# A change to a kernel

A Trainium2 kernel in Tile for eight cores. Each change is traced through the code before it is run; then its result is given, and at the end why.

## The inputs

From the reference program:

~~~python
kernel_name = 'mk_perceiver_d1_seqx_r2_007a16'
~~~

The reference program's inputs, by name, type and shape, before any split over the cores:

~~~text
x: bfloat16 [2, 512, 512]
ctx_768: bfloat16 [2, 8192, 384]
L0_xattn_Wq: bfloat16 [512, 512]
L0_xattn_bq: bfloat16 [512]
L0_xattn_Wk: bfloat16 [512, 384]
L0_xattn_bk: bfloat16 [512]
L0_xattn_Wv: bfloat16 [512, 384]
L0_xattn_bv: bfloat16 [512]
L0_xattn_Wo: bfloat16 [512, 512]
L0_xattn_bo: bfloat16 [512]
L0_attn_w_q: bfloat16 [512, 512]
L0_attn_w_k: bfloat16 [512, 512]
L0_attn_w_v: bfloat16 [512, 512]
L0_attn_g_q: bfloat16 [32]
L0_attn_g_k: bfloat16 [32]
L0_attn_w_o: bfloat16 [512, 512]
L0_attn_b_o: bfloat16 [512]
L0_attn_gamma: bfloat16 [512]
L0_attn_beta: bfloat16 [512]
L0_ffn_w1: bfloat16 [2048, 512]
L0_ffn_conv_w: bfloat16 [2048, 1, 3]
L0_ffn_conv_b: bfloat16 [2048]
L0_ffn_w2: bfloat16 [512, 2048]
~~~

## The kernel

This version passes the check below. Parts that the changes do not touch are left out, as marked.

~~~python
import numpy as np
import ml_dtypes
import concourse.bass as bass
from concourse import mybir
F32 = mybir.dt.float32
BF = mybir.dt.bfloat16
I32 = mybir.dt.int32
A = mybir.AluOpType
AF = mybir.ActivationFunctionType
AX = mybir.AxisListType
G8 = [list(range(8))]
MAGIC = 12582912.0
R = 66
# ... lines 14 to 30 left out
class K:
    def __init__(self, tc, ins, outs):
        self.tc, self.nc, self.ins, self.out = tc, tc.nc, ins, outs[0]
# ... lines 34 to 36 left out
    def rsqrt_dve(self, x, p, n, tag, steps=3):
        nc, sm = self.nc, self.small
        y = sm.tile([128, n], F32, tag=tag + "y", name=tag + "y")
        a = sm.tile([128, n], F32, tag=tag + "a", name=tag + "a")
        nc.vector.tensor_single_scalar(a[:p].bitcast(I32), x.bitcast(I32), 1, op=A.logical_shift_right)
        nc.vector.tensor_scalar(y[:p].bitcast(I32), a[:p].bitcast(I32), -1.0, float(0x5F3759DF), op0=A.mult, op1=A.add)
        for _ in range(steps):
            nc.vector.tensor_tensor(a[:p], y[:p], y[:p], op=A.mult)
            nc.vector.scalar_tensor_tensor(a[:p], a[:p], -0.5, x, op0=A.mult, op1=A.mult)
            nc.vector.scalar_tensor_tensor(y[:p], a[:p], 1.5, y[:p], op0=A.add, op1=A.mult)
        return y
    def allgather(self, out, in_, pat, stream, sizes=None):
        with self.tc.collective(replica_groups=G8, shared_outs=[out], sems=1, stream=stream) as cc:
            (r,) = cc.sems
            inc = cc.remote_dma_broadcast_einops(out, in_, remote_sem=r, repeat=pat, sizes=sizes)
            cc.wait_inc(r, inc, acquire=[out])
    def reduce_scatter(self, out, in_, pat, stream):
        with self.tc.collective(replica_groups=G8, shared_outs=[out], shared_ins=[in_], sems=1, stream=stream) as cc:
            (r,) = cc.sems
            inc = cc.remote_dma_broadcast_einops(out, in_, remote_sem=r, reduce=pat, op=A.add)
            cc.wait_inc(r, inc, acquire=[out], acquire_for_writing=[in_])
    def misc(self, shape, dt=F32):
        return self.ps_misc.tile(shape, dt, tag="misc", name="misc")
    def ring(self, shape, dt=F32):
        return self.ps_ring.tile(shape, dt, tag="ring", name="ring")
    def load(self):
        nc, w, ins = self.nc, self.w, self.ins
        pid = nc.sync.partition_id()
        bf = ml_dtypes.bfloat16
        self.ones = w.tile([128, 128], BF, name="ones")
        nc.vector.memset(self.ones[:], 1.0)
        self.busy = self.work.tile([128, 512], BF, tag="fu", name="busy")
        nc.vector.memset(self.busy[:], 0.0)
        self.ln8 = w.tile([128, 1], F32, name="ln8")
# ... lines 71 to 76 stand in the diff
        self.ident = w.tile([128, 128], BF, name="ident")
        tab = nc.inline_tensor(np.eye(128).astype(bf), name="ident_tab")
        nc.gpsimd.dma_start(out=self.ident[:], in_=tab[:, :])
        self.vec = w.tile([30, 128], BF, name="vec")
        for i, n in enumerate(("L0_xattn_bq", "L0_xattn_bk")):
            nc.gpsimd.dma_start(out=self.vec[8 * i:8 * i + 8, :].rearrange("p (a i) -> p a i", a=2),
                                in_=ins[n][:].rearrange("(p i) -> p i", i=64).unsqueeze(1).to_broadcast([8, 2, 64]))
        for i, n in enumerate(("L0_xattn_bv", "L0_attn_beta", "L0_attn_gamma")):
            nc.gpsimd.dma_start(out=self.vec[16 + 4 * i:20 + 4 * i, :], in_=ins[n][:].rearrange("(t p) -> t p", p=128))
        for i, n in enumerate(("L0_attn_g_q", "L0_attn_g_k")):
            nc.gpsimd.dma_start(out=self.vec[28 + i:29 + i, :].rearrange("p (a i) -> p a i", a=4),
                                in_=ins[n][:].unsqueeze(0).unsqueeze(0).to_broadcast([1, 4, 32]))
        def tr(name, src, rows, cols):
            t = w.tile([128, cols // 128, rows], BF, tag=name, name=name)
            nc.sync.dma_start_transpose(out=t[:], in_=src)
            return t
        wk, wq = ins["L0_xattn_Wk"], ins["L0_xattn_Wq"]
        self.wkT = [None, None]
        self.wqT = [None, None]
        self.ctxT = [[None, None], [None, None]]
        ctx = lambda b, c: tr(f"ctxT{b}{c}", ins["ctx_768"][b, c * 512:(c + 1) * 512, :], 512, 384)
        self.wkT[0] = tr("wk0", wk[0:128, :], 128, 384)
# ... lines 99 to 101 left out
        xo = self.work.tile([128, 512], BF, tag="fu", name="xo")
# ... lines 103 to 106 left out
        self.wkT[1] = tr("wk1", wk[128:512, :], 384, 384)
        self.wqT[1] = tr("wq1", wq[128:512, :], 384, 512)
        self.bqr = w.tile([1, 512], BF, name="bqr")
        nc.scalar.dma_start(out=self.bqr[:], in_=ins["L0_xattn_bq"][:].unsqueeze(0))
# ... lines 111 to 114 left out
        self.woT = tr("wo", ins["L0_xattn_Wo"][:, :], 512, 512)
        self.cwr = w.tile([16, 384], BF, name="cwr")
        nc.sync.dma_start(out=self.cwr[:], in_=ins["L0_ffn_conv_w"][:, :, :].rearrange("(i p) o t -> i (p o t)", p=128))
        def rows(name, n):
            t = w.tile([R, n], BF, name=name + "r")
            nc.sync.dma_start(out=t[:], in_=ins[name][:].unsqueeze(0).to_broadcast([R, n]))
            return t
        self.bo_r = rows("L0_xattn_bo", 512)
        self.abo_r = rows("L0_attn_b_o", 512)
        self.xr = []
        for b in range(2):
# ... lines 126 to 129 left out
            self.xr.append(t)
        self.aw = {}
        for n in ("w_q", "w_k", "w_v", "w_o"):
            t = w.tile([128, 4, 512], BF, name="a" + n)
            nc.sync.dma_start(out=t[:], in_=ins["L0_attn_" + n][:, :].rearrange("(t p) d -> p t d", p=128))
            self.aw[n] = t
# ... lines 136 to 138 left out
        stab = nc.inline_tensor(np.repeat(np.eye(16), 64, axis=1).reshape(16, 16, 64).astype(bf), name="sel_tab")
        nc.sync.dma_start(out=self.sel[:], in_=stab[:, :, :])
        self.bones = w.tile([128, 128], BF, name="bones")
        btab = nc.inline_tensor(np.kron(np.eye(4), np.ones((32, 32))).astype(bf), name="bones_tab")
# ... lines 143 to 152 left out
            nc.gpsimd.memset(t[:, :, 64:66], 1.0)
        self.mhalf = w.tile([128, 32], F32, name="mhalf")
        nc.gpsimd.memset(self.mhalf[:], -0.5)
        self.ones_f = w.tile([128, 128], F32, name="onesf")
        nc.gpsimd.memset(self.ones_f[:], 1.0)
        self.tbias = w.tile([128, 1], F32, name="tbias")
        nc.gpsimd.memset(self.tbias[:], -0.27 * 15.0)
    def vectors(self):
        nc, w = self.nc, self.w
        ps = self.ps_acc.tile([128, 30], BF, tag="acc", name="acc")
        nc.tensor.transpose(ps[:], self.vec[:], self.ident[:30, :30])
        self.cols = w.tile([128, 30], F32, name="cols")
        nc.vector.tensor_copy(self.cols[:], ps[:])
        self.bq, self.bk = self.cols[:, 0:8], self.cols[:, 8:16]
        self.bv_c, self.beta_c, self.gamma_f = self.cols[:, 16:20], self.cols[:, 20:24], self.cols[:, 24:28]
    def lnorm(self, x, xn, n, tag, first=False):
        nc, sm = self.nc, self.small
        st = sm.tile([128, n, 6], F32, tag=tag + "st", name=tag + "st")
        mv = sm.tile([128, n, 2], F32, tag=tag + "mv", name=tag + "mv")
        for t in range(n):
            nc.vector.bn_stats(out=st[:, t, :], in_=x[:, t, :])
# ... lines 174 to 181 stand in the diff
            rs = self.rsqrt_dve(ve[:], 128, n, tag)
        for t in range(n):
            nc.vector.tensor_scalar(xn[:, t, :], x[:, t, :], mv[:, t, 0:1], rs[:, t:t + 1], op0=A.subtract, op1=A.mult)
    def start(self):
        nc = self.nc
        xn = self.work.tile([128, 4, 512], BF, tag="t4b", name="xn")
        idle = self.misc([128, 512])
        def warm(n):
            for _ in range(n):
# ... lines 191 to 198 stand in the diff
            ps = self.ring([128, 4, 128], BF)
            for k in range(4):
                nc.tensor.transpose(ps[:, k, :], xn[:, t, k * 128:(k + 1) * 128], self.ident[:])
            (nc.scalar.copy if t == 1 else nc.vector.tensor_copy)(xnT[:, :, t * 128:(t + 1) * 128], ps[:])
        self.xnT = xnT
        run = lambda job: [None for _ in job]
        run(self.kpair(0, 0, act=True))
        run(self.qpair(0, 0, act=True, ps=self.ps_acc.tile([128, 512], F32, tag="acc", name="acc")))
        self.fill(0)
        run(self.kpair(0, 1))
        self.fill(1)
        run(self.qpair(0, 1))
    def wq(self, k, c0, c1):
        return self.wqT[0][:, k, c0:c1] if c1 <= 128 else self.wqT[1][:, k, c0 - 128:c1 - 128]
    def qpair(self, b, p, act=False, ps=None):
        nc = self.nc
        ps = self.misc([128, 512]) if ps is None else ps
        for k in range(4):
            for g in range(4):
                h = p * 64 + 32 * (g % 2)
                nc.tensor.matmul(ps[32 * g:32 * g + 32, :], lhsT=self.wq(k, h, h + 32), rhs=self.xnT[:, k, :],
# ... lines 220 to 223 left out
        if act:
            nc.scalar.activation(q[:], ps[:], AF.Identity, bias=self.bq[:, p:p + 1])
        else:
            nc.vector.tensor_scalar(q[:], ps[:], self.bq[:, p:p + 1], None, op0=A.add)
        self.qT[b][p] = [q, q]
    def lnown(self):
        nc, sm = self.nc, self.small
        x = self.xo
        self.xon = self.work.tile([128, 512], BF, tag="xn1", name="xon")
        st = sm.tile([128, 6], F32, name="lost")
        mv = sm.tile([128, 2], F32, name="lomv")
        rs = sm.tile([128, 1], F32, name="lors")
        nc.vector.bn_stats(out=st[:], in_=x[:])
        yield
        nc.vector.bn_aggr(out=mv[:], in_=st[:])
        nc.vector.tensor_scalar(mv[:, 1:2], mv[:, 1:2], 1e-5, None, op0=A.add)
        self.rsqrt(rs[:], mv[:, 1:2], 1)
        yield
        nc.vector.tensor_scalar(self.xon[:], x[:], mv[:, 0:1], rs[:], op0=A.subtract, op1=A.mult)
        yield
    def qown(self):
        nc = self.nc
        xn = self.xon
        ps = self.misc([128, 4, 128], BF)
        for k in range(4):
            nc.tensor.transpose(ps[:, k, :], xn[:, k * 128:(k + 1) * 128], self.ident[:])
        self.xoT = self.work.tile([128, 4, 128], BF, tag="y", name="xoT")
# ... lines 251 to 253 left out
    def qgather(self):
        nc, w = self.nc, self.work
        ps = self.misc([128, 4, 2, 64])
        for g in range(4):
            o = ps[:, g, :, :].rearrange("p b q -> p (b q)")
            nc.tensor.matmul(o, lhsT=self.bqr[0:1, g * 128:(g + 1) * 128], rhs=self.ones[0:1, :], start=True, stop=False)
# ... lines 260 to 263 left out
        for b, g0 in ((0, 2), (1, 0)):
# ... lines 265 to 270 left out
            self.allgather(qa[:], qs[:].rearrange("p s t c -> p (s t) c"), "R p t c -> S p t R c", "q")
            for p in range(2 * g0, 8):
                slot = [(0 if c == p % 2 else n) + p // 2 - g0 for c in range(2)]
                self.qT[b][p] = [qa[:, i, :, :].rearrange("p r c -> p (r c)") for i in slot]
    def wk(self, k, c0, c1):
        return self.wkT[0][:, k, c0:c1] if c1 <= 128 else self.wkT[1][:, k, c0 - 128:c1 - 128]
    def kpair(self, b, p, act=False, ps=None):
        nc = self.nc
        ps = self.misc([128, 512]) if ps is None else ps
        for k in range(3):
            for g in range(4):
                h = p * 64 + 32 * (g % 2)
                nc.tensor.matmul(ps[32 * g:32 * g + 32, :], lhsT=self.wk(k, h, h + 32),
# ... lines 284 to 287 left out
        if act:
            nc.scalar.activation(t[:], ps[:], AF.Identity, bias=self.bk[:, p:p + 1])
        else:
            nc.vector.tensor_scalar(t[:], ps[:], self.bk[:, p:p + 1], None, op0=A.add)
        self.kT[b][p] = t
    def vchunk(self, b, half, j):
        nc = self.nc
        ps = self.misc([128, 2, 256])
# ... lines 296 to 312 left out
    def fill(self, u):
        nc = self.nc
        b, p, j = u // 32, (u // 4) % 8, u % 4
        sp = [self.ring([128, 2, 512]) for _ in range(2)]
        for c in range(2):
            for h in range(2):
                r = 64 * c + 32 * h
                nc.tensor.matmul(sp[c][:, h, :], lhsT=self.kT[b][p][r:r + 32, j * 128:(j + 1) * 128],
                                 rhs=self.qT[b][p][c][r:r + 32, :], start=True, stop=True)
        out = []
        for c in range(2):
            e = self.pp.tile([128, 2, 512], BF, tag="p", name="p")
            nc.scalar.activation(e[:], sp[c][:], AF.Exp, scale=float(1.0 / np.sqrt(32.0)))
            out.append(e)
        self.es[u] = out
    def pv(self, u):
        nc = self.nc
        b, p, j = u // 32, (u // 4) % 8, u % 4
        es = self.es.pop(u)
        half, o = p // 4, (p % 4) * 64
        if j == 0:
            self.acc = self.ps_acc.tile([128, 512], F32, tag="acc", name="acc")
        acc = self.acc
        v = self.v[b][half][j]
        for c in range(2):
            fst, lst = (j == 0 and c == 0), (j == 3 and c == 1)
            for h in range(2):
                nc.tensor.matmul(acc[32 * h:32 * h + 32, :], lhsT=v[:, c, o + 32 * h:o + 32 * h + 32], rhs=es[c][:, h, :],
                                 start=fst, stop=lst)
                nc.tensor.matmul(acc[64 + 32 * h:96 + 32 * h, :], lhsT=self.ones[:, 0:32], rhs=es[c][:, h, :],
                                 start=fst, stop=lst)
        if j == 3:
            self.evict(b, p)
    def evict(self, b, p):
        nc = self.nc
        if p == 0:
            self.oT[b] = self.work.tile([128, 4, R], BF, tag=f"oT{b}", name="oT")
        s = self.send[p % 2]
        nc.vector.tensor_copy(s[:, :, 0:64], self.acc[:].rearrange("p (s q) -> p s q", s=8))
        nc.gpsimd.tensor_copy(s[:, 1:8, 64], s[:, 0:7, 63])
        nc.gpsimd.tensor_copy(s[:, 0:7, 65], s[:, 1:8, 0])
        rq = self.sendp.tile([128, R], F32, tag="rq", name="rq")
        self.reduce_scatter(rq[:], s[:], "R p S f -> S p f", "rs")
        r = (p % 2) * 64
        def divide():
# ... lines 358 to 364 stand in the diff
        raws = [self.w1raw[:].rearrange("p a b -> p (a b)"), self.w2raw[:].rearrange("p a b -> p (a b)")]
        for i in range(2):
            for h in range(2):
                nc.vector.tensor_reduce(ws[:, i, h:h + 1], raws[i][:, 512 * h:512 * h + 512], axis=AX.X, op=A.add,
                                        apply_absolute_value=True)
                yield i + h == 2
        wall = sm.tile([128, 8, 4], F32, name="wall")
        self.allgather(wall[:], ws[:].rearrange("p a b -> p (a b)"), "R p f -> S p R f", "prep")
        self.perm = w.tile([R, R], BF, name="perm")
        nc.vector.tensor_copy(self.perm[:], self.perm_f[:])
        ps = self.misc([128, 3, 16], BF)
        for t in range(3):
            nc.tensor.transpose(ps[:, t, :], self.cwr[:, t::3], self.ident[:16, :16])
        self.cwf = w.tile([128, 3, 16], F32, name="cwf")
        nc.vector.tensor_copy(self.cwf[:], ps[:])
        yield
        yield True
        ps = self.misc([128, 32])
        nc.tensor.matmul(ps[:], lhsT=self.ones_f[:], rhs=wall[:].rearrange("p r f -> p (r f)"), start=True, stop=True)
        g = w.tile([128, 2], F32, name="g")
        for i in range(2):
            nc.vector.tensor_reduce(g[:, i:i + 1], ps[:].rearrange("p (r a f) -> p a r f", a=2, f=2)[:, i], axis=AX.XY, op=A.add)
# ... lines 387 to 391 left out
        for i in range(2):
            for h in range(2):
                f = raws[i][:, 512 * h:512 * h + 512]
                neg = self.work.tile([128, 512], BF, tag="vs", name="neg")
# ... lines 396 to 400 left out
        self.w2T = w.tile([128, 2, 2, 8, 256], BF, name="w2T")
        def pieces():
            for k in range(4):
                yield self.w1T[:, k], self.w1raw[:, k, :]
            for i in range(2):
                for c in range(2):
                    yield self.w2T[:, i, c], self.w2raw[:, i, c * 256:c * 256 + 256]
# ... lines 408 to 411 left out
        bvb = self.work.tile([128, 4, R], BF, tag="fT", name="bvb")
        nc.vector.tensor_copy(bvb[:], self.bv_c.unsqueeze(2).to_broadcast([128, 4, R]))
        self.gqblk = w.tile([128, 128], BF, name="gqblk")
        nc.vector.tensor_scalar(self.gqblk[:], self.bones[:], self.cols[:, 28:29], None, op0=A.mult)
        self.gksel = w.tile([128, 4], BF, name="gksel")
        nc.vector.tensor_scalar(self.gksel[:], self.bones[:, 0::32], self.cols[:, 29:30], None, op0=A.mult)
        for n in ("w_q", "w_k"):
            yield True
            ps = self.misc([1, 512])
            for k in range(4):
                nc.tensor.matmul(ps[:], lhsT=bb[:, k:k + 1], rhs=self.aw[n][:, k, :], start=(k == 0), stop=(k == 3))
            br = w.tile([1, 512], BF, name="br" + n)
            nc.vector.tensor_copy(br[:], ps[:])
            self.brow[n] = br
            self.allgather(*next(pieces), "R p c -> S p R c", "prep")
            t = self.aw[n]
            for k in range(4):
                nc.vector.tensor_scalar(t[:, k, :], t[:, k, :], self.gamma_f[:, k:k + 1], None, op0=A.mult)
        yield True
        ps = self.misc([R, 512])
        for k in range(4):
            nc.tensor.matmul(ps[:], lhsT=bvb[:, k, :], rhs=self.woT[:, k, :], start=(k == 0), stop=(k == 3))
        bo = self.work.tile([R, 512], F32, tag="x2", name="bo")
        nc.vector.tensor_tensor(bo[:], ps[:], self.bo_r[:], op=A.add)
        self.xres = []
        for b in range(2):
            t = w.tile([R, 512], F32, name=f"xres{b}")
            nc.gpsimd.tensor_tensor(t[:], bo[:], self.xr[b][:], op=A.add)
            self.xres.append(t)
        yield
# ... lines 442 to 448 stand in the diff
                    self.allgather(*piece, "R p c -> S p R c", "prep")
            yield
    def bank(self, shape, dt=F32):
        if not self.tail:
            return self.misc(shape, dt)
        return self.ring(shape, dt)
    def warm(self, n):
# ... lines 456 to 465 stand in the diff
            self.rsqrt(out, x, n)
    def transposed(self, src, n, name, ident=None):
        nc = self.nc
        ps = self.bank([128, 4, n], BF)
        for k in range(4):
            nc.tensor.transpose(ps[:, k, :], src[0:n, k * 128:(k + 1) * 128], self.ident[:n, :n] if ident is None else ident)
# ... lines 472 to 477 stand in the diff
                self.nc.tensor.matmul(ps[:, g, :], lhsT=vall[:, kt, g * 128:(g + 1) * 128], rhs=self.ones[:, 0:R],
                                      start=(g == 0 and kt == 0), stop=False, skip_group_check=True)
    def gated(self, ps, vall, tt, kt):
        for g in range(4):
            for r in range(4):
                h = 4 * g + r
                self.nc.tensor.matmul(ps[32 * r:32 * r + 32, g, :], lhsT=vall[:, kt, h * 32:h * 32 + 32], rhs=tt[kt][:, r, g, :],
# ... lines 485 to 494 stand in the diff
        st = sm.tile([R, 6], F32, tag="s1st", name="s1st")
        mv = sm.tile([R, 2], F32, tag="s1mv", name="s1mv")
        nc.vector.bn_stats(out=st[:], in_=x1[:])
        nc.vector.bn_aggr(out=mv[:], in_=st[:])
        ve = sm.tile([R, 2], F32, tag="s1ve", name="s1ve")
        nc.vector.tensor_scalar(ve[:, 0:1], mv[:, 1:2], 1.0 + 1e-5, 1e-10, op0=A.mult, op1=A.add)
# ... lines 501 to 506 stand in the diff
        nc.gpsimd.tensor_tensor(un[:], ve[:, 0:1], r1[:, 0:1], op=A.mult)
        nc.gpsimd.tensor_tensor(un[:], un[:], r1[:, 1:2], op=A.mult)
        self.warm(9)
        yield 2
        xT = self.transposed(xn, R, "xT")
        yield 1
        def projT(n):
            ps = self.bank([128, 4, R])
            for g in range(4):
                nc.tensor.matmul(ps[:, g, :], lhsT=self.brow[n][0:1, g * 128:(g + 1) * 128], rhs=self.ones[0:1, 0:R],
                                 start=(g == 0), stop=False, skip_group_check=True)
            for g in range(4):
                for k in range(4):
                    nc.tensor.matmul(ps[:, g, :], lhsT=self.aw[n][:, k, g * 128:(g + 1) * 128], rhs=xT[:, k, :],
                                     start=False, stop=(g == 3 and k == 3), skip_group_check=True)
            return ps
        ksend = wk.tile([128, 4, 64], BF, tag="ksend", name="ksend")
        qT = wk.tile([128, 4, R], BF, tag="qT", name="qT")
# ... lines 525 to 615 stand in the diff
            t = ttall[:, kt]
            for rr in range(2):
                sp = self.ring([128, 2, 512])
                for r in range(2):
                    row = 32 * (2 * rr + r)
                    for c in range(4):
                        nc.tensor.matmul(sp[:, r, c * R:(c + 1) * R],
                                         lhsT=kall[row:row + 32, c, :, :].rearrange("p a b -> p (a b)")[:, kt::4],
                                         rhs=qT[row:row + 32, c, :], start=True, stop=True)
# ... lines 625 to 647 stand in the diff
        yield 1
        ps = self.bank([R, 512])
# ... lines 650 to 656 stand in the diff
        nc.vector.bn_aggr(out=mv[:], in_=st[:])
        ve = sm.tile([R, 1], F32, tag="s3ve", name="s3ve")
# ... lines 659 to 674 stand in the diff
        gs = sm.tile([R, 1], F32, tag="gs", name="gs")
        nc.vector.tensor_tensor(gs[:], mx[:], self.g[:R, 0:1], op=A.mult)
        dgx = sm.tile([R, R], F32, tag="dgx", name="dgx")
        nc.vector.tensor_scalar(dgx[:], self.perm_f[:], gs[:], None, op0=A.mult)
# ... lines 679 to 686 stand in the diff
        nc.tensor.matmul(ps[:], lhsT=self.ones_f[:R, :], rhs=dgx[:], start=True, stop=True)
        sxb = sm.tile([128, R], F32, tag="sxb", name="sxb")
        nc.vector.tensor_copy(sxb[:], ps[:])
        yield 1
        hT = wk.tile([128, 16, R], BF, tag="hT", name="hT")
        for lo, hi in ((0, 6), (6, 11), (11, 16)):
            ps = self.bank([128, hi - lo, R])
            for i in range(lo, hi):
                for k in range(4):
                    nc.tensor.matmul(ps[:, i - lo, :], lhsT=self.w1T[:, k, i // 2, (i % 2) * 128:(i % 2) * 128 + 128],
                                     rhs=xqT[:, k, :], start=(k == 0), stop=(k == 3))
            nc.vector.tensor_tensor(hT[:, lo:hi, :], ps[:], sxb[:].unsqueeze(1).to_broadcast([128, hi - lo, R]), op=A.mult)
            yield 1
# ... lines 700 to 705 stand in the diff
            for ii in range(8):
                i = hb * 8 + ii
# ... lines 708 to 728 stand in the diff
        nc.vector.tensor_reduce(mh[:], ps[:], axis=AX.X, op=A.max)
        nc.vector.tensor_scalar(mh[:], mh[:], 2e-5, 1.0 / 127.0, op0=A.max, op1=A.mult)
        sh = sm.tile([64, 1], F32, tag="sh", name="sh")
        nc.vector.reciprocal(sh[:], mh[0:64])
        dgh = sm.tile([64, 64], F32, tag="dgh", name="dgh")
        nc.vector.tensor_scalar(dgh[:], self.ident_f[:64, :64], sh[:], None, op0=A.mult)
# ... lines 735 to 763 stand in the diff
            tc.sbuf_pool(name="w", bufs=1) as self.w,
            tc.sbuf_pool(name="work", bufs=1) as self.work,
            tc.sbuf_pool(name="small", bufs=1) as self.small,
            tc.sbuf_pool(name="pp", bufs=8) as self.pp,
            tc.sbuf_pool(name="qp", bufs=8) as self.qp,
            tc.sbuf_pool(name="vp", bufs=8) as self.vp,
            tc.sbuf_pool(name="sendp", bufs=2) as self.sendp,
            tc.psum_pool(name="ring", bufs=3) as self.ps_ring,
            tc.psum_pool(name="accp", bufs=1) as self.ps_acc,
            tc.psum_pool(name="miscp", bufs=1) as self.ps_misc,
        ):
            self.qT = [[None] * 8, [None] * 8]
            self.kT = [[None] * 8, [None] * 8]
            self.v = [[[None] * 4, [None] * 4], [[None] * 4, [None] * 4]]
            self.oT = [None, None]
            self.es = {}
            self.tail = False
            self.later = {}
            ET = mybir.EngineType
            with tc.manual_schedule(engines={ET.PE, ET.Activation, ET.DVE, ET.Pool}):
                self.load()
                self.start()
# ... lines 786 to 792 stand in the diff
        K, V, Q = self.kpair, self.vchunk, self.qpair
        prep, post, own = self.prep(), self.post(0), self.lnown()
        jobs = {
            0: V(0, 0, 0), 1: V(0, 0, 1), 2: V(0, 0, 2), 3: V(0, 0, 3), 4: K(0, 2), 5: Q(0, 2), 6: K(0, 3), 7: Q(0, 3),
# ... lines 797 to 805 stand in the diff
            if u % 4 == 0 and u:
# ... lines 807 to 812 stand in the diff
                f()
# ... lines 814 to 832 stand in the diff
~~~

## The check

Each version is built for the chip and then run in the instruction-level simulator with its race detector on. The run must end, and the outputs must be finite and agree with the reference within bounds. A version can fail by a data race, a semaphore race, a deadlock, NaN or inf, wrong values, a read of memory that it has not written, or a refusal by the build. The simulator fills memory that was never written with NaN and refuses most reads of bytes that still belong to an earlier tile. Tile gives a tile its slot at its first write; tiles of one tag take their slots in the order in which the code first writes them, while other ready work may be reordered; a deadlock over slots is found when the kernel is built.

## Change 1, to the kernel above

~~~diff
--- before.py
+++ after.py
@@ -71,6 +71,7 @@
         nc.vector.memset(self.ln8[:], float(8.0 * np.log(2.0)))
         self.eps = w.tile([128, 1], F32, name="eps")
         nc.vector.memset(self.eps[:], 1e-5)
+        nc.scalar.preload_act_table_set("natural_log_exp_and_others")
         self.x0 = self.work.tile([128, 4, 512], BF, tag="t4a", name="x0")
         for t in range(4):
             nc.scalar.dma_start(out=self.x0[:, t, :], in_=ins["x"][0, t * 128:(t + 1) * 128, :])
@@ -174,8 +175,8 @@
             nc.vector.bn_aggr(out=mv[:, t, :], in_=st[:, t, :])
         if first:
             rs = sm.tile([128, n], F32, tag=tag + "rs", name=tag + "rs")
-            nc.scalar.activation(rs[:], mv[:, :, 1], AF.Sqrt, bias=self.eps[:])
-            nc.vector.reciprocal(rs[:], rs[:])
+            nc.scalar.activation(rs[:], mv[:, :, 1], AF.Ln, bias=self.eps[:])
+            nc.scalar.activation(rs[:], rs[:], AF.Exp, scale=-0.5)
         else:
             ve = sm.tile([128, n], F32, tag=tag + "ve", name=tag + "ve")
             nc.vector.tensor_scalar(ve[:], mv[:, :, 1], 1e-5, None, op0=A.add)
@@ -191,8 +192,6 @@
                 nc.tensor.matmul(idle[:], lhsT=self.ones[:], rhs=self.busy[:], start=True, stop=True)
         warm(21)
         self.lnorm(self.x0, xn, 4, "ln", first=True)
-        warm = self.small.tile([1, 2], F32, name="warm")
-        nc.scalar.activation(warm[:], self.ones[0:1, 0:2], AF.Exp)
         self.vectors()
         xnT = self.work.tile([128, 4, 512], BF, tag="t4c", name="xnT")
         for t in range(4):
@@ -358,7 +357,7 @@
             rc = self.rcall[r:r + 64, 4 * b + p // 2, :]
             nc.vector.reciprocal(rc, rq[64:128, :])
             nc.vector.tensor_tensor(self.oT[b][r:r + 64, p // 2, :], rq[0:64, :], rc, op=A.mult)
-        self.later.setdefault(32 * b + 4 * p + 8, []).append(divide)
+        self.later.setdefault(32 * b + 4 * p + 7 + (p < 7), []).append(divide)
     def prep(self):
         nc, w, sm = self.nc, self.w, self.small
         ws = sm.tile([128, 2, 2], F32, name="ws")
@@ -442,7 +441,7 @@
         self.dg = w.tile([128, 16, 3, 128], BF, name="dg")
         for i in range(16):
             for t in range(3):
-                nc.vector.tensor_scalar(self.dg[:, i, t, :], self.ident[:], self.cwf[:, t, i:i + 1], None, op0=A.mult)
+                nc.gpsimd.tensor_scalar(self.dg[:, i, t, :], self.ident[:], self.cwf[:, t, i:i + 1], None, op0=A.mult)
             if i % 2 == 0:
                 piece = next(pieces, None)
                 if piece:
@@ -456,10 +455,10 @@
         if not self.tail:
             return
         for _ in range(n):
-            self.nc.tensor.matmul(self.idle[:], lhsT=self.ones[:], rhs=self.busy[:], start=True, stop=True)
-    def root(self, out, x, p, n, tag):
-        nc = self.nc
-        if self.tail:
+            self.nc.tensor.matmul(self.idle[:], lhsT=self.ones[:], rhs=self.woT[:, 0, :], start=True, stop=True)
+    def root(self, out, x, p, n, tag, act=False):
+        nc = self.nc
+        if self.tail or act:
             nc.scalar.activation(out, x, AF.Ln, scale=65536.0)
             nc.scalar.activation(out, out, AF.Exp, scale=-0.5, bias=self.ln8[:p])
         else:
@@ -472,6 +471,11 @@
         t = self.work.tile([128, 4, n], BF, tag=name, name=name)
         nc.vector.tensor_copy(t[:], ps[:])
         return t
+    def second(self, ps, hq, lo, hi):
+        for i in range(lo, hi):
+            for c in range(2):
+                self.nc.tensor.matmul(ps[64 * c:64 * c + 64, :], lhsT=hq[:, i, :], rhs=self.w2T[:, i % 2, c, i // 2, :],
+                                      start=(i == 0), stop=(i == 15))
     def vsum(self, ps, vall):
         for g in range(4):
             for kt in range(4):
@@ -485,10 +489,11 @@
                                       start=False, stop=(kt == 3 and g == 3), skip_group_check=True)
     def post(self, b):
         nc, wk, sm = self.nc, self.work, self.small
+        tail = b == 1
         ps = self.bank([R, 512])
         for k in range(4):
             if k == 3:
-                self.warm(9)
+                self.warm(4)
             nc.tensor.matmul(ps[:], lhsT=self.oT[b][:, k, :], rhs=self.woT[:, k, :], start=(k == 0), stop=(k == 3))
         x1 = wk.tile([R, 512], F32, tag="x1", name="x1")
         nc.vector.tensor_tensor(x1[:], ps[:], self.xres[b][:], op=A.add)
@@ -501,6 +506,7 @@
         nc.vector.tensor_scalar(ve[:, 1:2], mv[:, 1:2], 1e-5, None, op0=A.add)
         r1 = sm.tile([R, 2], F32, tag="s1r", name="s1r")
         self.root(r1[:], ve[:], R, 2, "s1")
+        yield -4
         xn = wk.tile([R, 512], BF, tag="xn1", name="xn1")
         nc.vector.tensor_scalar(xn[:], x1[:], mv[:, 0:1], r1[:, 0:1], op0=A.subtract, op1=A.mult)
         un = sm.tile([R, 1], F32, tag="un", name="un")
@@ -525,91 +531,79 @@
         sq = wk.tile([128, 2, 4, R], BF, tag="sq", name="sq")
         nrm = wk.tile([128, 2, 4, R], F32, tag="nrm", name="nrm")
         kall = wk.tile([128, 4, 8, 64], BF, tag="t4a", name="kall")
-        if self.tail:
+        vall = wk.tile([128, 4, 512], BF, tag="t4b", name="vall")
+        vs = wk.tile([64, 512], BF, tag="vs", name="vs")
+        gk = sm.tile([64, 16], F32, tag="gk", name="gk")
+        gq = wk.tile([128, 4, R], F32, tag="gq", name="gq")
+        def vproj():
+            ps = self.bank([64, 512])
+            for k in range(4):
+                nc.tensor.matmul(ps[:], lhsT=xT[:, k, 0:64], rhs=self.aw["w_v"][:, k, :], start=(k == 0), stop=(k == 3))
+            return ps
+        def gate_k():
+            pg = self.misc([64, 16])
+            for g in range(4):
+                nc.tensor.matmul(pg[:, g * 4:g * 4 + 4], lhsT=ksend[:, g, :], rhs=self.gksel[:], start=True, stop=True)
+            if not tail:
+                nc.vector.tensor_copy(gk[:], pg[:])
+                pg = gk
+            nc.scalar.activation(gk[:], pg[:], AF.Tanh, scale=0.5)
+        def values(ps):
+            nc.vector.tensor_scalar(gk[:], gk[:], 0.375, 0.625, op0=A.mult, op1=A.add)
+            nc.vector.tensor_scalar(gk[:], gk[:], un[0:64], None, op0=A.mult)
+            nc.vector.tensor_tensor(vs[:].rearrange("p (h d) -> p h d", h=16), ps[:].rearrange("p (h d) -> p h d", h=16),
+                                    gk[:].unsqueeze(2).to_broadcast([64, 16, 32]), op=A.mult)
+            self.allgather(vall[:], vs[:], "R (u t) f -> S (R u) t f", "ag", sizes={"u": 16})
+        def gate_q():
+            ps = self.misc([128, 4, R])
+            nc.tensor.matmul(ps[:], lhsT=self.gqblk[:], rhs=qT[:], start=True, stop=True)
+            if not tail:
+                nc.vector.tensor_copy(gq[:], ps[:])
+                ps = gq
+            nc.scalar.activation(gq[:], ps[:], AF.Tanh, scale=0.5)
+            nc.gpsimd.tensor_scalar(gq[:], gq[:], 0.1875, 0.3125, op0=A.mult, op1=A.add)
+            nc.gpsimd.tensor_tensor(x1[:], x1[:], self.abo_r[:], op=A.add)
+        if tail:
             pk = projT("w_k")
             nc.scalar.activation(sq[:, 0], pk[:], AF.Square)
             pq = projT("w_q")
-            ns = [self.misc([128, 4, R]), self.bank([128, 4, R])]
+            nc.scalar.activation(sq[:, 1], pq[:], AF.Square)
+            ns = [self.misc([128, 4, R]), self.ps_acc.tile([128, 4, R], F32, tag="acc", name="acc")]
             for i in range(2):
-                if i:
-                    nc.scalar.activation(sq[:, 1], pq[:], AF.Square)
                 nc.tensor.matmul(ns[i][:], lhsT=self.bones[:], rhs=sq[:, i], start=True, stop=True)
                 nc.vector.tensor_scalar(nrm[:, i], ns[i][:], 1e-24, None, op0=A.max)
                 self.root(nrm[:, i], nrm[:, i], 128, None, "")
-                if i == 0:
-                    nc.vector.tensor_tensor(ksend[:], pk[:, :, 0:64], nrm[:, 0, :, 0:64], op=A.mult)
-                    self.allgather(kall[:], ksend[:], "R p t c -> S p t R c", "ag")
-                else:
-                    nc.vector.tensor_tensor(qT[:], pq[:], nrm[:, 1], op=A.mult)
             nc.scalar.preload_act_table_set("exp_and_others")
+            pv = vproj()
+            nc.vector.tensor_tensor(ksend[:], pk[:, :, 0:64], nrm[:, 0, :, 0:64], op=A.mult)
+            self.allgather(kall[:], ksend[:], "R p t c -> S p t R c", "ag")
+            nc.vector.tensor_tensor(qT[:], pq[:], nrm[:, 1], op=A.mult)
+            gate_k()
+            values(pv)
         else:
             raw = wk.tile([128, 2, 4, R], F32, tag="hT", name="raw")
             for i, n in enumerate(("w_k", "w_q")):
                 ps = projT(n)
                 nc.vector.tensor_copy(raw[:, i], ps[:])
                 nc.vector.tensor_tensor(sq[:, i], raw[:, i], raw[:, i], op=A.mult)
-                yield 1
+                yield 2 if i else 1
             for i in range(2):
                 ps = self.bank([128, 4, R])
                 nc.tensor.matmul(ps[:], lhsT=self.bones[:], rhs=sq[:, i], start=True, stop=True)
                 nc.vector.tensor_scalar(nrm[:, i], ps[:], 1e-24, None, op0=A.max)
+                self.root(nrm[:, i], nrm[:, i], 128, None, "", act=True)
                 if i == 0:
                     yield 1
-            x = nrm[:].rearrange("p i g q -> p (i g q)")
-            y = sm.tile([128, 8 * R], F32, tag="nry", name="nry")
-            a = sm.tile([128, 8 * R], F32, tag="nra", name="nra")
-            nc.vector.tensor_single_scalar(a[:].bitcast(I32), x.bitcast(I32), 1, op=A.logical_shift_right)
-            nc.vector.tensor_scalar(y[:].bitcast(I32), a[:].bitcast(I32), -1.0, float(0x5F3759DF), op0=A.mult, op1=A.add)
-            yield -1
-            for it in range(2):
-                nc.vector.tensor_tensor(a[:], y[:], y[:], op=A.mult)
-                if it:
-                    yield -1
-                nc.vector.scalar_tensor_tensor(a[:], a[:], -0.5, x, op0=A.mult, op1=A.mult)
-                if it == 0:
-                    yield -1
-                nc.vector.scalar_tensor_tensor(y[:], a[:], 1.5, y[:], op0=A.add, op1=A.mult)
-            yield -1
-            y = y[:].rearrange("p (i g q) -> p i g q", i=2, g=4)
-            nc.vector.tensor_tensor(ksend[:], raw[:, 0, :, 0:64], y[:, 0, :, 0:64], op=A.mult)
+            nc.scalar.preload_act_table_set("exp_and_others")
+            yield -4
+            nc.vector.tensor_tensor(ksend[:], raw[:, 0, :, 0:64], nrm[:, 0, :, 0:64], op=A.mult)
             self.allgather(kall[:], ksend[:], "R p t c -> S p t R c", "ag")
-            nc.vector.tensor_tensor(qT[:], raw[:, 1], y[:, 1], op=A.mult)
+            nc.vector.tensor_tensor(qT[:], raw[:, 1], nrm[:, 1], op=A.mult)
+            yield 2
+            gate_k()
             yield 1
-        pg = self.misc([64, 16])
-        for g in range(4):
-            nc.tensor.matmul(pg[:, g * 4:g * 4 + 4], lhsT=ksend[:, g, :], rhs=self.gksel[:], start=True, stop=True)
-        gk = sm.tile([64, 16], F32, tag="gk", name="gk")
-        if not self.tail:
-            nc.vector.tensor_copy(gk[:], pg[:])
-            pg = gk
-        nc.scalar.activation(gk[:], pg[:], AF.Tanh, scale=0.5)
-        if not self.tail:
-            pgq = self.misc([128, 4, R])
-            nc.tensor.matmul(pgq[:], lhsT=self.gqblk[:], rhs=qT[:], start=True, stop=True)
-            gq = wk.tile([128, 4, R], F32, tag="gq", name="gq")
-            nc.vector.tensor_copy(gq[:], pgq[:])
-            nc.scalar.activation(gq[:], gq[:], AF.Tanh, scale=0.5)
-            yield 1
-        nc.vector.tensor_scalar(gk[:], gk[:], 0.375, 0.625, op0=A.mult, op1=A.add)
-        nc.vector.tensor_scalar(gk[:], gk[:], un[0:64], None, op0=A.mult)
-        ps = self.bank([64, 512])
-        for k in range(4):
-            nc.tensor.matmul(ps[:], lhsT=xT[:, k, 0:64], rhs=self.aw["w_v"][:, k, :], start=(k == 0), stop=(k == 3))
-        vs = wk.tile([64, 512], BF, tag="vs", name="vs")
-        nc.vector.tensor_tensor(vs[:].rearrange("p (h d) -> p h d", h=16), ps[:].rearrange("p (h d) -> p h d", h=16),
-                                gk[:].unsqueeze(2).to_broadcast([64, 16, 32]), op=A.mult)
-        vall = wk.tile([128, 4, 512], BF, tag="t4b", name="vall")
-        self.allgather(vall[:], vs[:], "R (u t) f -> S (R u) t f", "ag", sizes={"u": 16})
-        yield 1
-        if self.tail:
-            ps = self.misc([128, 4, R])
-            nc.tensor.matmul(ps[:], lhsT=self.gqblk[:], rhs=qT[:], start=True, stop=True)
-            gq = wk.tile([128, 4, R], F32, tag="gq", name="gq")
-            nc.scalar.activation(gq[:], ps[:], AF.Tanh, scale=0.5)
-        nc.gpsimd.tensor_scalar(gq[:], gq[:], 0.1875, 0.3125, op0=A.mult, op1=A.add)
-        x1b = x1
-        nc.gpsimd.tensor_tensor(x1b[:], x1[:], self.abo_r[:], op=A.add)
-        yield 1
+            gate_q()
+            yield 2
         ttall = wk.tile([128, 4, 4, 4, R], BF, tag="big", name="ttall")
         tt = []
         for kt in range(4):
@@ -625,23 +619,33 @@
                 nc.scalar.activation(t[:, 2 * rr:2 * rr + 2, :, :], sp[:, :, 0:4 * R].rearrange("p r (c q) -> p r c q", c=4),
                                      AF.Tanh, scale=15.0, bias=self.tbias[:])
             tt.append(t)
-            if self.tail:
+            if tail:
                 if kt == 0:
+                    gate_q()
+                self.warm(1)
+                if kt == 2:
                     ps = self.misc([128, 4, R])
-                self.warm(2)
-                if kt == 1:
                     self.vsum(ps, vall)
-                if kt:
-                    self.gated(ps, vall, tt, kt - 1)
+                    self.gated(ps, vall, tt, 0)
+                    self.gated(ps, vall, tt, 1)
+                if kt == 3:
+                    self.gated(ps, vall, tt, 2)
             else:
                 yield 1
-        if not self.tail:
+                if kt == 1:
+                    values(vproj())
+                    yield 1
+        if not tail:
+            yield 2
+            self.hold = True
             ps = self.misc([128, 4, R])
             self.vsum(ps, vall)
             self.gated(ps, vall, tt, 0)
             yield 1
             self.gated(ps, vall, tt, 1)
             self.gated(ps, vall, tt, 2)
+            yield 1
+        self.hold = False
         self.gated(ps, vall, tt, 3)
         fT = wk.tile([128, 4, R], BF, tag="fT", name="fT")
         nc.vector.tensor_tensor(fT[:], ps[:], gq[:], op=A.mult)
@@ -650,7 +654,7 @@
         for k in range(4):
             nc.tensor.matmul(ps[:], lhsT=fT[:, k, :], rhs=self.aw["w_o"][:, k, :], start=(k == 0), stop=(k == 3))
         x2 = wk.tile([R, 512], F32, tag="x2", name="x2")
-        nc.vector.tensor_tensor(x2[:], ps[:], x1b[:], op=A.add)
+        nc.vector.tensor_tensor(x2[:], ps[:], x1[:], op=A.add)
         st = sm.tile([R, 6], F32, tag="s3st", name="s3st")
         mv = sm.tile([R, 2], F32, tag="s3mv", name="s3mv")
         nc.vector.bn_stats(out=st[:], in_=x2[:])
@@ -659,16 +663,19 @@
         nc.vector.tensor_scalar(ve[:], mv[:, 1:2], 1e-5, None, op0=A.add)
         r3 = sm.tile([R, 1], F32, tag="s3r", name="s3r")
         self.rsqrt(r3[:], ve[:], 1)
+        yield -3
         xc = wk.tile([R, 512], F32, tag="xc", name="xc")
         nc.vector.tensor_scalar(xc[:], x2[:], mv[:, 0:1], None, op0=A.subtract)
         mx = sm.tile([R, 1], F32, tag="mx", name="mx")
         nc.vector.tensor_reduce(mx[:], xc[:], axis=AX.X, op=A.max, apply_absolute_value=True)
+        yield -1
         nc.vector.tensor_tensor(mx[:], mx[:], r3[:], op=A.mult)
         nc.vector.tensor_scalar(mx[:], mx[:], 1e-5, 1.0 / 127.0, op0=A.max, op1=A.mult)
         sc = sm.tile([R, 1], F32, tag="sc", name="sc")
         nc.vector.reciprocal(sc[:], mx[:])
         nc.vector.tensor_tensor(sc[:], sc[:], r3[:], op=A.mult)
         nc.vector.tensor_scalar(xc[:], xc[:], sc[:], MAGIC, op0=A.mult, op1=A.add)
+        yield -1
         xqb = wk.tile([R, 512], BF, tag="xqb", name="xqb")
         nc.vector.tensor_scalar(xqb[:], xc[:], -MAGIC, 127.0, op0=A.add, op1=A.min)
         nc.vector.tensor_scalar(xqb[:], xqb[:], -128.0, None, op0=A.max)
@@ -679,8 +686,8 @@
         x2c = wk.tile([128, 256], F32, tag="x2c", name="x2c")
         nc.gpsimd.tensor_copy(x2c[0:64, :], x2[0:64, 0:256])
         nc.gpsimd.tensor_copy(x2c[64:128, :], x2[0:64, 256:512])
-        self.warm(14)
-        yield 4
+        self.warm(8)
+        yield 1
         xqT = self.transposed(xqb, R, "xqT", self.perm[:])
         yield 1
         ps = self.misc([128, R])
@@ -700,6 +707,7 @@
         h2 = wk.tile([128, 16, 64], F32, tag="t4c", name="h2")
         m1 = sm.tile([128, 2, 64], F32, tag="m1", name="m1")
         m2 = sm.tile([128, 2, 64], F32, tag="m2", name="m2")
+        convs = []
         for hb in range(2):
             ps = self.bank([128, 8, 64])
             nc.tensor.matmul(ps[:], lhsT=self.cbr[:], rhs=self.sel[:, hb * 8:hb * 8 + 8, :], start=True, stop=False, skip_group_check=True)
@@ -708,21 +716,24 @@
                 for t in range(3):
                     nc.tensor.matmul(ps[:, ii, :], lhsT=self.dg[:, i, t, :], rhs=hT[:, i, t:t + 64], start=False,
                                      stop=(t == 2 and ii == 7), skip_group_check=True)
-            th = sm.tile([128, 8, 64], F32, tag="nry", name="th")
+            th = sm.tile([128, 8, 64], F32, tag=("nry", "nra")[hb], name="th")
+            src = ps[:]
+            if not tail:
+                src = h2[:, hb * 8:hb * 8 + 8, :]
+                nc.vector.tensor_copy(src, ps[:])
+            nc.scalar.activation(th[:], src, AF.Tanh, scale=0.5)
+            convs.append((th, src))
+            yield 1
+        yield -1
+        for hb, (th, src) in enumerate(convs):
             h = h2[:, hb * 8:hb * 8 + 8, :]
-            if not self.tail:
-                nc.vector.tensor_copy(h, ps[:])
-                ps = h2[:, hb * 8:hb * 8 + 8, :]
-            nc.scalar.activation(th[:], ps[:] if self.tail else ps, AF.Tanh, scale=0.5)
-            if not self.tail:
-                yield 1
-            nc.vector.scalar_tensor_tensor(h, th[:], 1.0, ps[:] if self.tail else ps, op0=A.add, op1=A.mult)
-            nc.vector.tensor_reduce(m1[:, hb, :], h2[:, hb * 8:hb * 8 + 8, :].rearrange("p i s -> p s i"), axis=AX.X, op=A.max,
-                                    apply_absolute_value=True)
-            if self.tail:
-                yield 1
+            nc.vector.scalar_tensor_tensor(h, th[:], 1.0, src, op0=A.add, op1=A.mult)
+            nc.vector.tensor_reduce(m1[:, hb, :], h.rearrange("p i s -> p s i"), axis=AX.X, op=A.max, apply_absolute_value=True)
+            if not hb:
+                yield -1
         nc.vector.tensor_tensor(m2[:], m1[:, 0:1, :].to_broadcast([128, 2, 64]), m1[:, 1:2, :].to_broadcast([128, 2, 64]), op=A.max)
-        self.warm(2)
+        self.warm(6)
+        yield 3
         ps = self.misc([128, 128])
         nc.tensor.transpose(ps[:], m2[:].rearrange("p a b -> p (a b)"), self.ident_f[:])
         mh = sm.tile([128, 1], F32, tag="mh", name="mh")
@@ -735,29 +746,39 @@
         go = sm.tile([128, 1], F32, tag="go", name="go")
         nc.vector.tensor_scalar(go[:], mh[:], self.g[:, 1:2], 0.5, op0=A.mult, op1=A.mult)
         self.warm(4)
-        yield 1
+        yield 2
+        self.hold = True
         ps = self.misc([128, 64])
         nc.tensor.matmul(ps[:], lhsT=self.ones_f[:64, :], rhs=dgh[:], start=True, stop=True)
         hq = wk.tile([128, 16, 64], BF, tag="xc", name="hq")
+        self.warm(5)
+        po = self.ring([128, 256]) if tail else None
         for hb in range(2):
             h = h2[:, hb * 8:hb * 8 + 8, :]
             nc.vector.tensor_tensor(h, h, ps[:].unsqueeze(1).to_broadcast([128, 8, 64]), op=A.mult)
+            if not hb:
+                yield -1
             nc.vector.tensor_scalar(h, h, MAGIC, MAGIC + 127.0, op0=A.add, op1=A.min)
             nc.vector.tensor_scalar(hq[:, hb * 8:hb * 8 + 8, :], h, MAGIC - 128.0, -MAGIC, op0=A.max, op1=A.add)
-        self.warm(5)
-        yield 2
-        ps = self.bank([128, 256])
-        for i in range(16):
-            for c in range(2):
-                nc.tensor.matmul(ps[64 * c:64 * c + 64, :], lhsT=hq[:, i, :], rhs=self.w2T[:, i % 2, c, i // 2, :],
-                                 start=(i == 0), stop=(i == 15))
+            if tail:
+                self.second(po, hq, 8 * hb, 8 * hb + 8)
+        if not tail:
+            self.hold = False
+            yield 1
+            self.hold = True
+            po = self.misc([128, 256])
+            self.second(po, hq, 0, 8)
+            yield 1
+            self.second(po, hq, 8, 16)
+            self.hold = False
+        ps = po
         y = wk.tile([128, 256], BF, tag="y", name="y")
         nc.vector.scalar_tensor_tensor(y[:], ps[:], go[:], x2c[:], op0=A.mult, op1=A.add)
         yall = wk.tile([128, 8, 256], BF, tag="big", name="yall")
         self.allgather(yall[:], y[:], "R p f -> S p R f", "out")
         o = self.out[b].rearrange("(r p) (h c) -> h p r c", p=64, h=2)
         nc.sync.dma_start(out=o[0], in_=yall[0:64])
-        (nc.scalar if self.tail else nc.sync).dma_start(out=o[1], in_=yall[64:128])
+        (nc.scalar if tail else nc.sync).dma_start(out=o[1], in_=yall[64:128])
     def run(self):
         tc = self.tc
         with (
@@ -786,7 +807,7 @@
                 self.units()
                 self.tail = True
                 self.nc.scalar.preload_act_table_set("natural_log_exp_and_others")
-                self.idle = self.ps_acc.tile([128, 512], F32, tag="acc", name="acc")
+                self.idle = self.ring([128, 512])
                 for _ in self.post(1):
                     next(self.rest, None)
     def units(self):
@@ -797,9 +818,15 @@
             8: self.qown(), 9: self.qgather(), 10: (), 11: K(0, 4), 12: V(0, 1, 0), 14: V(0, 1, 1), 15: V(0, 1, 2), 16: V(0, 1, 3),
             17: K(0, 5), 18: V(1, 0, 0), 19: V(1, 0, 1), 20: K(0, 6), 22: V(1, 0, 2), 24: K(0, 7),
             27: K(1, 0), 28: V(1, 0, 3), 30: K(1, 1), 31: V(1, 1, 0), 32: V(1, 1, 1), 33: K(1, 2), 34: V(1, 1, 2),
-            35: K(1, 3), 37: V(1, 1, 3), 42: K(1, 4), 43: K(1, 5), 44: K(1, 6), 45: K(1, 7),
+            35: K(1, 3),
         }
-        wait, bank, need = 0, None, True
+        loose = [(43, K(1, 4)), (47, V(1, 1, 3)), (48, K(1, 5)), (52, K(1, 6)), (56, K(1, 7))]
+        bank, self.wait, self.need, self.hold = None, 0, True, False
+        def step(taken):
+            self.wait -= 1
+            if self.wait <= 0 and not (taken and self.need):
+                n = next(post, 1)
+                self.need, self.wait = n > 0, abs(n)
         for u in range(64):
             if 0 < u < 63:
                 self.fill(u + 1)
@@ -807,6 +834,13 @@
                 self.pv(u - 1)
             for _ in jobs.get(u, ()):
                 pass
+            taken = False
+            if u >= 36:
+                if loose and not self.hold and (self.wait > 2 or loose[0][0] <= u):
+                    for _ in loose.pop(0)[1]:
+                        pass
+                    taken = True
+                step(taken)
             if u % 4:
                 self.pv(u - 1)
             for f in self.later.pop(u, []):
@@ -814,19 +848,16 @@
             next(own, None)
             if u >= 6 and (u not in jobs or not bank):
                 bank = next(prep, None)
-            if u >= 36:
-                wait -= 1
-                if wait <= 0 and (u not in jobs or not need):
-                    wait = next(post, 1)
-                    need, wait = wait > 0, abs(wait)
+            if 36 <= u < 63:
+                step(taken)
         for _ in prep:
             pass
         self.rest = post
         self.pv(63)
+        for _ in range(3):
+            next(post, None)
         for u in sorted(self.later):
             for f in self.later[u]:
                 f()
-        self.busy = self.work.tile([128, 512], BF, tag="fu", name="busy")
-        self.nc.gpsimd.memset(self.busy[:], 0.0)
 def kernel(tc, ins, outs):
     K(tc, ins, outs).run()
~~~

### Trace

1. The hunks, in order.
- `load`: preload of the ln/exp activation set.
- `lnorm(first=True)`: Sqrt and reciprocal become Ln and Exp(-0.5).
- `start`: a warming Exp and its small tile go.
- `evict`: `divide` key becomes `32b+4p+7+(p<7)`.
- `prep`: the `dg` products move to gpsimd.
- `warm`: rhs is `woT[:, 0, :]`; `root` gains `act`.
- `second`: new helper, matmuls into a [128,256] PSUM tile.
- `post`: local `tail`, closures for gates and values, new yields, `nra` as second `th` tag, `po` in ring or misc.
- `run`: `idle` moves from acc to ring.
- `units`: `loose` jobs, `step` twice per u, `hold`, three extra `next(post)`; `busy` refill removed.

2. First layer norm. `AF.Ln, bias=self.eps[:]`, then `AF.Exp, scale=-0.5`, gives (var+1e-5)^-0.5. `eps` is memset a line before the preload. Both functions are in the one set, as the Trainium skill's ScalarE page says of `natural_log_exp_and_others`. The removed `warm = self.small.tile` has no later reader. Correct.

3. `root`: exp(-0.5·ln(65536x)+8 ln 2) = x^-0.5. `ln8` covers 128 rows. The clamp 1e-24 keeps the argument positive, so no NaN. In post(0) `act=True` selects this; tag and n are then unused.

4. Divide key. For b=0, p=7 the key is 35. `evict(0,7)` comes from `pv(31)` at u=32, so the pop at u=35 follows the registration. For p=6 the key stays 32, and that pop follows `pv` in u=32. So all of `oT[0]` is written before post(0) starts at u=36. For b=1, p=7 the key is 67, taken after the loop, before post(1).

5. `dg` on gpsimd: `ident`, `cwf` and `dg` are SBUF tiles, and `cwf` is a PSUM copy made by vector. No PSUM operand reaches Pool. `gate_q` gives Pool only `gq`, `x1` and `abo_r`, also SBUF.

6. Can an open misc tile (one slot) meet another misc writer in PE order? The steps of post(0) are run by hand, two per u, `wait` starting at 0.
- u=36: segment 1, yields -4. u=37: wait 3 > 2, K(1,4) taken. u=38: segment 2. u=39: 3, 4. u=40: 5. u=41: 6, 7 (yield -4).
- u=42: V(1,1,3) taken. u=43: 8. u=44: 9. u=45: 10. u=46: 11, 12. u=47: 13, 14.
- u=48: K(1,5) due; `need` True, no step. u=49: 15, 16. u=50 second step: 17, `hold` True, misc opened. u=51: 18, then 19 (`fT` read, `hold` False).
- u=52: K(1,6). u=53: 20. u=54: 21. u=55: 22, 23. u=56: K(1,7). u=57 to 61: 24 to 33. u=63: 34.
- Three extra nexts: 35, 36, 37.
At each loose job no post misc tile is open, so no cycle arises there. Prep's turn at u=51 falls between segments 18 and 19. Its printed misc uses precede the `dg` loop, and prep has had most u from 36, so at most `dg` remains, on Pool.

7. Are loose jobs in time? `fill(48)` at u=47 needs K(1,4): done at 37. `fill(52)` at 51: done at 48. `fill(56)` at 55: done at 52. `fill(60)` at 59: done at 56. `pv(51)` needs V(1,1,3): done at 42. All hold.

8. Segment 37 leaves `po` in misc half accumulated while tail starts. Does post(1) write misc before segment 38? Its first segment uses `self.bank`, which with `tail` True is ring, `idle` in ring, and then `yield -4`. The next call is `next(self.rest, None)`, which runs `self.second(po, hq, 8, 16)` and reads `po` into `y`. No misc writer lies between, so PE order completes it. `second` uses start only at i=0, and the two c halves lie in different quadrants, where the skill's PSUM page calls groups of one bank independent.

9. Ring slots in tail: three, `idle` holds one from the first `warm(4)`. `pk` and `pq` take the other two, `ns` uses misc and acc, so `vproj()` must wait. What releases `pk`? Its Square on ACT and `ksend` on DVE. `ksend` needs `nrm[:,0]`, from `ns[0]`, whose matmul precedes `vproj` on PE; DVE before it needs only `ns[1]`, also earlier on PE. PE waits on DVE, DVE on nothing later in PE. No cycle.

10. Later tail ring users: `sp` alternates over two slots, each freed by Tanh. The two conv tiles in `convs` fill both slots until the second loop reads them on DVE; the code between takes no ring tile. `po` comes after `warm(5)`, with the conv tiles read. In misc: `gate_k` is freed by Tanh, `gate_q` at kt=0 by Tanh, then the `gated` tile at kt=2 lives to `fT`. acc was freed by `evict(1,7)`.

11. Values. `vs`, `vall`, `gk`, `gq` are declared earlier but written only in the closures, so slots follow first writes. Order for post(0): `gate_k` (9), `gate_q` (10), `values` (13), `vsum` (17). For tail: `gate_k`, `values`, `gate_q`, `vsum`. `x1` gets `abo_r` before `x2` reads it, and `xn` read it before. `raw` (tag hT) is last read in segment 8, `hT` first written in 26. `nra` holds 2048 bytes per partition, under the former 2112.

12. `dg` is read from segment 29 at u=59. From u=37 one piece per u covers sixteen by about 53, if the `bo` segment is done by 36. One suspicion stays: segment 1 reads `self.xres` in the first step of u=36, ahead of that u's prep turn, whereas it formerly came after. Printed misc turns free before 36 are u=21, 23, 25, 26, 29. Whether `bo` fits depends on yields in lines 387 to 400, which are left out, so this cannot be settled and no failure is shown.

13. `warm` reads `woT[:, 0, :]`, [128,512] BF, loaded in `load` and never overwritten in the printed code. The dropped `busy` refill leaves no reader of `self.busy` outside `start`.

14. Weighing: no fault found on the printed lines. The riskiest new accesses are the half-open `po` across the switch to tail, closed by the ring `bank` and the first `yield -4`, and `vproj` waiting for `pk`, closed by `ksend` being independent of later PE work. What remains is the unseen pacing of prep. A pass is forecast.

Verdict before the run: it passes the check (chance of passing: 74 in 100).

### Result

The version passed the check.

## Why change 1 passed

A near version deadlocked:

~~~text
concourse.bass_interp.DeadlockException: Deadlock detected!
Tile misc_2501 (needed by I-2502, InstMatmult from kernel.py::282) is waiting for a slot of tag 'misc' (without tag= or offset=, a tile's tag is its name) of pool 'miscp' (bufs=1); all of that tag's slots are held by misc_2458.
If the tiles on a line above must be live at the same time, raise bufs= for their tag or give some of them another tag.
Core 0, ins I-2503, InstMatmult from kernel.py::282 deadlocked waiting for instruction I-2502, InstMatmult from kernel.py::282 to start in instruction I-2503
[cut]
~~~

From that version to this one:

~~~diff
--- before.py
+++ after.py
@@ -638,4 +638,5 @@
         if not tail:
             yield 2
+            self.hold = True
             ps = self.misc([128, 4, R])
             self.vsum(ps, vall)
@@ -645,4 +646,5 @@
             self.gated(ps, vall, tt, 2)
             yield 1
+        self.hold = False
         self.gated(ps, vall, tt, 3)
         fT = wk.tile([128, 4, R], BF, tag="fT", name="fT")
@@ -746,4 +748,5 @@
         self.warm(4)
         yield 2
+        self.hold = True
         ps = self.misc([128, 64])
         nc.tensor.matmul(ps[:], lhsT=self.ones_f[:64, :], rhs=dgh[:], start=True, stop=True)
@@ -761,9 +764,12 @@
                 self.second(po, hq, 8 * hb, 8 * hb + 8)
         if not tail:
+            self.hold = False
             yield 1
+            self.hold = True
             po = self.misc([128, 256])
             self.second(po, hq, 0, 8)
             yield 1
             self.second(po, hq, 8, 16)
+            self.hold = False
         ps = po
         y = wk.tile([128, 256], BF, tag="y", name="y")
@@ -815,6 +821,6 @@
             35: K(1, 3),
         }
-        loose = [(46, K(1, 4)), (48, V(1, 1, 3)), (50, K(1, 5)), (54, K(1, 6)), (58, K(1, 7))]
-        bank, self.wait, self.need = None, 0, True
+        loose = [(43, K(1, 4)), (47, V(1, 1, 3)), (48, K(1, 5)), (52, K(1, 6)), (56, K(1, 7))]
+        bank, self.wait, self.need, self.hold = None, 0, True, False
         def step(taken):
             self.wait -= 1
@@ -831,5 +837,5 @@
             taken = False
             if u >= 36:
-                if loose and (self.wait > 2 or loose[0][0] <= u):
+                if loose and not self.hold and (self.wait > 2 or loose[0][0] <= u):
                     for _ in loose.pop(0)[1]:
                         pass
@@ -849,4 +855,6 @@
         self.rest = post
         self.pv(63)
+        for _ in range(3):
+            next(post, None)
         for u in sorted(self.later):
             for f in self.later[u]:
~~~

The weakest place is the one `misc` slot (`bufs=1`). Post(0) opens a `misc` tile with `self.vsum(ps, vall)`, yields twice, and finishes it with `self.gated(ps, vall, tt, 3)`. A `kpair` traced between those points puts its matmul earlier on PE than the remaining `gated` matmuls. It waits for a slot that only work behind it can free.

The near version does this. Traced by hand, its `loose` leaves K(1,5) at 50. The segment that opens the tile runs in the second step of u=49, and at u=50 the job is due. The message shows an `InstMatmult` waiting for tag `misc`, held by `misc_2458`; Line 282 is the matmul of `kpair` (line 283 of the printed kernel, moved up one by the hunks above it), so the waiter is K(1,5). The holder is the `vsum` tile, since no other `misc` tile is opened between it and K(1,5).

Here `(48, K(1, 5))` is taken at u=48 and, through `taken and self.need`, blocks both steps. The tile opens in the second step of u=50 and closes in the second step of u=51. K(1,6) is due at 52, so no loose job falls between. `not self.hold` would refuse a job at u=51, but none is due and `self.wait` is 1, so in this schedule the thresholds decide and the flag is a guard. The rule comes from the message and the code's order on PE. The near version gives no program, so nothing reaches a chip.

The trace in hindsight. Step 6 decided it: its hand schedule places K(1,5) at u=48 and the open tile between u=50 and u=51, and recounting agrees. Step 12 is false in "Printed misc turns free before 36 are u=21, 23, 25, 26, 29": 13 is also absent from `jobs`, and prep, having yielded True at u=9, takes its misc turn there, so there are six. Its "lines 387 to 400, which are left out" is false too: lines 392 to 395 are printed, and lines 408 to 411 are also left out. The result settles that step's doubt: `self.xres` exists when post(0) first runs. That doubt, and step 6's claim that at most `dg` remains in prep at u=51, rested on left-out lines.

To carry over. When jobs sharing a one-slot PSUM tag are re-paced among generator segments, run the schedule by hand and check that no job's first write falls between the first matmul and the last read of a tile held open across a yield.
